# A change to a kernel

A Trainium2 kernel in raw Bass. Each change is traced through the code before it is run; then its result is given, and at the end why.

## The inputs

From the reference program:

~~~python
kernel_name = 'mk_adj_resnorm_d2_adj_r2_0d8848'
_drawn_inputs = setup_inputs
def setup_inputs(seed: int=0):
    np.random.seed(seed)
    _w = jnp.asarray
    def _rec_inputs():
        import jax
        import jax.numpy as jnp
        _gk = jax.random.key(seed)
        x = -0.0005207 + 1.001 * jax.random.normal(jax.random.fold_in(_gk, 1), (4096, 128), jnp.float32)
        _a = jax.random.bernoulli(jax.random.fold_in(_gk, 2), 0.00195312, (4096, 4096))
        _a = jnp.logical_or(_a, jnp.swapaxes(_a, -1, -2))
        _a = jnp.logical_or(_a, jnp.eye(4096, dtype=bool))
        _af = _a.astype(jnp.float32)
        _af = _af * jax.random.uniform(jax.random.fold_in(_gk, 3), (4096, 4096), jnp.float32, 0.05, 5.41998)
        adj = _af
        return (x, adj)
    x, adj = _rec_inputs()
    def _L0_gnn_setup():
        import jax, jax.numpy as jnp
        import numpy as np
        N = 4096
        C = 128
        key = jax.random.key(seed)
        k1, k2, k3 = jax.random.split(key, 3)
        x = jax.random.normal(k1, (N, C), dtype=jnp.float32)
        evals = jax.random.uniform(k2, (N,), dtype=jnp.float32)
        evecs = jax.random.normal(k3, (N, N), dtype=jnp.float32)
        t = jnp.ones((1,), dtype=jnp.float32)
        return {'x': x, 'evals': evals, 'evecs': evecs, 't': t}
    _L0_gnn_all = _L0_gnn_setup()
    _L0_gnn_in = {k: v for k, v in _L0_gnn_all.items() if k in ('evals', 't')}
    del _L0_gnn_all
    def _L1_gnn_setup():
        import jax, jax.numpy as jnp
        import numpy as np
        N = 4096
        F_IN = 128
        F_OUT = 128
        key = jax.random.key(seed)
        k1, k2, k3, k4 = jax.random.split(key, 4)
        x = jax.random.normal(k1, (N, F_IN), dtype=jnp.float32)
        adj = jax.random.uniform(k2, (N, N), dtype=jnp.float32)
        bound = 1.0 / np.sqrt(F_IN)
        W = jax.random.uniform(k3, (F_OUT, F_IN), minval=-bound, maxval=bound, dtype=jnp.float32)
        b = jax.random.uniform(k4, (F_OUT,), minval=-bound, maxval=bound, dtype=jnp.float32)
        return {'x': x, 'adj': adj, 'W': W, 'b': b}
    _L1_gnn_all = _L1_gnn_setup()
    _L1_gnn_in = {k: v for k, v in _L1_gnn_all.items() if k in ('W', 'b')}
    del _L1_gnn_all
    return {'x': x, 'adj': adj, 'L0_gnn_evals': _L0_gnn_in['evals'], 'L0_gnn_t': _L0_gnn_in['t'], 'L1_gnn_W': _L1_gnn_in['W'], 'L1_gnn_b': _L1_gnn_in['b']}
def setup_inputs(seed=0):
    import zlib
    import numpy as np
    out = dict(_drawn_inputs(seed))
    spreads = {}
    factors = {}
    for name, (base, spread) in spreads.items():
        noise = np.random.default_rng([zlib.crc32(name.encode()), seed]).standard_normal(out[name].shape)
        drawn = base * np.exp(spread * noise) if base else spread * noise
        out[name] = jnp.asarray(drawn.astype(out[name].dtype))
    for name, factor in factors.items():
        out[name] = (out[name] * factor).astype(out[name].dtype)
    return out
~~~

## The kernel

This version passes the check below. Lines that stand in the diff are not repeated here, as marked.

~~~python
import concourse.bass as bass
from concourse import mybir
from contextlib import ExitStack
def spectral_gcn_kernel(
    nc: bass.Bass,
    x: bass.AP,
    adj: bass.AP,
    adj_t: bass.AP,
    evals: bass.AP,
    t: bass.AP,
    w_t: bass.AP,
    b: bass.AP,
    out: bass.AP,
):
    fp32 = mybir.dt.float32
    fp32r = mybir.dt.float32r
    ALU = mybir.AluOpType
    ACT = mybir.ActivationFunctionType
    P = nc.NUM_PARTITIONS
    N, C = x.shape
    TILES = N // P
    BANKS = 8
# ... lines 23 to 39 stand in the diff
    with ctx:
        def sb(name, shape, dt=fp32):
            return ctx.enter_context(nc.sbuf_tensor(name, shape, dt))
# ... lines 43 to 56 stand in the diff
        evals_sb = sb("evals_sb", [P, TILES])
        t_sb = sb("t_sb", [P, 1])
        t_eff = sb("t_eff", [P, 1])
        decay = sb("decay", [P, TILES])
        coefs = sb("coefs", [P, TILES])
        row_parts = sb("row_parts", [P, TILES, HALVES])
        row_sum = sb("row_sum", [P, TILES])
        row_zero = sb("row_zero", [P, TILES])
        row_safe = sb("row_safe", [P, TILES])
        row_keep = sb("row_keep", [P, TILES])
        row_pow = sb("row_pow", [P, TILES])
        d_inv = sb("d_inv", [P, TILES])
        minus_half = sb("minus_half", [P, TILES])
        stats = sb("stats", [P, 2, GROUP, 6])
        moments = sb("moments", [P, 2, GROUP, 2])
        var_eps = sb("var_eps", [P, 2, GROUP])
        rstd = sb("rstd", [P, 2, GROUP])
# ... lines 74 to 82 stand in the diff
        stat_ready = sem("stat_ready")
        products_done = sem("products_done")
        constants_ready = sem("constants_ready")
        decay_step = sem("decay_step")
        coefs_ready = sem("coefs_ready")
        bank_done = sem("bank_done")
# ... lines 89 to 95 stand in the diff
        norm_step = sem("norm_step")
        var_ready = sem("var_ready")
        rstd_ready = sem("rstd_ready")
# ... lines 99 to 147 stand in the diff
            act.dma_start(t_sb[:, :], t.partition_broadcast(P)).then_inc(small_loaded, 16)
            act.dma_start(w_t_sb[:, :], w_t).then_inc(weights_loaded, 16)
# ... lines 150 to 171 stand in the diff
                for n, k in enumerate(turn_order(pas)):
# ... lines 173 to 215 stand in the diff
                pe.wait_ge(evacuated, c + 1)
                for m in range(GROUP):
                    cols = slice(m * P, (m + 1) * P)
                    if pas < 2:
                        mm = pe.transpose(psum[k][:, cols], evac[c % EVAC][:, cols], identity[:, :])
                    else:
                        mm = pe.matmul(psum[k][:, cols], evac[c % EVAC][:, cols], w_t_sb[:, :],
                                       start=True, stop=True)
                mm.then_inc(turned, 1)
            def last_products(pas):
                m = GROUP - 1
# ... lines 227 to 241 stand in the diff
                for n in range(BANKS - TURN_LAG, BANKS):
                    turn(pas, n)
            pe.wait_ge(constants_ready, 3)
# ... lines 245 to 255 stand in the diff
            pool.memset(minus_half[:, :], -0.5).then_inc(constants_ready, 1)
            pool.memset(identity[:, :], 0.0).then_inc(constants_ready, 1)
            pool.wait_ge(constants_ready, 2)
# ... lines 259 to 321 stand in the diff
        def _(dve):
            dve.wait_ge(small_loaded, 32)
# ... lines 324 to 338 stand in the diff
                steps[0] += 1
                dve.wait_ge(norm_step, steps[0])
            def row_stats(c, rows):
                s = c % 2
                for m in range(GROUP):
                    last = dve.bn_stats(stats[:, s, m, :], rows[:, m, :])
# ... lines 345 to 427 stand in the diff
    from concourse import mybir as _mybir
    from concourse.bass_utils import run_bass_kernel_spmd as _run
    x, adj = _np.asarray(inputs["x"]), _np.asarray(inputs["adj"])
    n, c = x.shape
    partitions = 128
    laid_out = {
        "x": x,
        "adj": adj,
        "adj_t": adj.T,
        "evals": _np.asarray(inputs["L0_gnn_evals"]).reshape(n // partitions, partitions).T,
        "t": _np.asarray(inputs["L0_gnn_t"]),
        "w_t": _np.asarray(inputs["L1_gnn_W"]).T,
        "b": _np.asarray(inputs["L1_gnn_b"]),
    }
    nc = _bacc.Bacc("TRN2", target_bir_lowering=False, num_devices=1)
    arrays, args = {}, []
    for name, a in laid_out.items():
        a = _np.ascontiguousarray(a)
        arrays[f"in_{name}_dram"] = a
        args.append(nc.dram_tensor(f"in_{name}_dram", a.shape, _mybir.dt.from_np(a.dtype), kind="ExternalInput").ap())
    args.append(nc.dram_tensor("out_0_dram", (n, c), _mybir.dt.float32, kind="ExternalOutput").ap())
    spectral_gcn_kernel(nc, *args)
    r = _run(nc, [arrays], core_ids=[0])
    return r.results[0]["out_0_dram"]
~~~

## The check

Each version is built for the chip and then run in the instruction-level simulator with its race detector on. The run must end, and the outputs must be finite and agree with the reference within bounds. A version can fail by a data race, a semaphore race, a deadlock, NaN or inf, wrong values, a read of memory that it has not written, or a refusal by the build. The simulator fills memory that was never written with NaN and refuses most reads of bytes that still belong to an earlier tile.

## Change 1, to the kernel above

~~~diff
--- before.py
+++ after.py
@@ -23,17 +23,19 @@
     BANK = N // BANKS
     GROUP = BANK // P
     GROUPS = TILES // GROUP
-    RAW = GROUP
+    RAW = 8
+    ROUNDS = TILES // RAW
     HALVES = 2
     HALF = N // HALVES
     HALF_BANKS = BANKS // HALVES
-    SPLIT = 4
+    UNITS = TILES * HALVES
+    HIGHS = 4
+    LOWS = 2
     STAT = GROUP
-    EVAC = 3
+    EVAC = 2
     TURN_LAG = 2
-    PEELED = BANKS // GROUP + 1
+    SPLITS_AT = (3, 7)
     EPS = 1e-5
-    LAST = TILES * HALVES
     x_v = x.rearrange("(t p) c -> p t c", p=P)
     out_v = out.rearrange("(t p) c -> p t c", p=P)
     ctx = ExitStack()
@@ -43,14 +45,13 @@
         def sem(name):
             return ctx.enter_context(nc.semaphore(name))
         raw = [sb(f"raw{s}", [P, N]) for s in range(RAW)]
-        high = [sb(f"high{s}", [P, HALF], fp32r) for s in range(SPLIT)]
-        low = [sb(f"low{s}", [P, HALF], fp32r) for s in range(SPLIT)]
+        high = [sb(f"high{s}", [P, HALF], fp32r) for s in range(HIGHS)]
+        low = [sb(f"low{s}", [P, HALF], fp32r) for s in range(LOWS)]
+        stat_row = [sb(f"stat_row{s}", [P, C]) for s in range(2)]
         stat_high = [sb(f"stat_high{s}", [P, C], fp32r) for s in range(STAT)]
         stat_low = [sb(f"stat_low{s}", [P, C], fp32r) for s in range(STAT)]
         nodes = sb("nodes", [P, TILES, C])
-        scaled = sb("scaled", [P, TILES, C])
         evac = [sb(f"evac{s}", [P, BANK]) for s in range(EVAC)]
-        result = [sb(f"result{s}", [P, GROUP, C]) for s in range(2)]
         identity = sb("identity", [P, P])
         w_t_sb = sb("w_t_sb", [C, C])
         bias_row = sb("bias_row", [P, C])
@@ -74,9 +75,10 @@
         psum = [ctx.enter_context(nc.psum_tensor(f"bank{k}", [P, BANK], fp32)) for k in range(BANKS)]
         x_loaded = sem("x_loaded")
         x_rest_loaded = sem("x_rest_loaded")
-        half_loaded = sem("half_loaded")
+        x_back = [sem(f"x_back{s}") for s in range(2)]
         small_loaded = sem("small_loaded")
         weights_loaded = sem("weights_loaded")
+        half_loaded = sem("half_loaded")
         raw_loaded = [sem(f"raw_loaded{s}") for s in range(RAW)]
         high_ready = sem("high_ready")
         low_ready = sem("low_ready")
@@ -89,7 +91,6 @@
         evacuated = sem("evacuated")
         turned = sem("turned")
         bank_read = sem("bank_read")
-        scaled_ready = sem("scaled_ready")
         row_step = sem("row_step")
         row_pow_ready = sem("row_pow_ready")
         d_inv_ready = sem("d_inv_ready")
@@ -99,49 +100,47 @@
         normed = sem("normed")
         bias_added = sem("bias_added")
         result_ready = sem("result_ready")
-        stored = [sem(f"stored{s}") for s in range(2)]
+        stored = sem("stored")
         block = ctx.enter_context(nc.Block())
         def first_tile(pas):
             return RAW if pas == 1 else 0
-        def raw_round(pas, g):
-            return (g + 1, g + 1 + GROUPS, g + 2 * GROUPS)[pas]
         def turn_order(pas):
             first = first_tile(pas + 1) // GROUP
             return [first] + [k for k in range(BANKS) if k != first]
-        def groups(engine, start, end, body):
-            with engine.Fori(start, end) as g:
-                for m in range(GROUP):
-                    body(g, m)
+        def tiles_of(k):
+            return slice(k * GROUP, (k + 1) * GROUP)
+        def loop(engine, start, end, tiles, body):
+            with engine.Fori(start, end) as i:
+                for m in range(tiles):
+                    body(i, m, i * tiles + m)
+        def peeled(start, end, tiles, body):
+            for j in range(start, end):
+                body(j // tiles, j % tiles, j)
         @block.sync
         def _(sp):
-            def load(source, pas, g, m, row):
-                if not (pas == 0 and isinstance(g, int) and g == 0):
-                    sp.wait_ge(low_ready, (g * GROUP + (pas * TILES + m - RAW + 1)) * HALVES)
+            def load(source, pas, m, j, row):
+                sp.wait_ge(low_ready, (j + (pas * TILES - RAW + 1)) * HALVES)
                 sp.dma_start(raw[m][:, :], source[bass.ds(row, P), :]).then_inc(raw_loaded[m], 16)
-            sp.dma_start(nodes[:, 0:GROUP, :], x_v[:, 0:GROUP, :]).then_inc(x_loaded, 16)
+            sp.dma_start(nodes[:, tiles_of(0), :], x_v[:, tiles_of(0), :]).then_inc(x_loaded, 16)
             sp.dma_start(raw[0][:, 0:HALF], adj[0:P, 0:HALF]).then_inc(half_loaded, 16)
             sp.dma_start(raw[0][:, HALF:N], adj[0:P, HALF:N]).then_inc(raw_loaded[0], 16)
-            load(adj, 0, 0, 1, P)
-            sp.dma_start(nodes[:, GROUP:TILES, :], x_v[:, GROUP:TILES, :]).then_inc(x_rest_loaded, 16)
-            for m in range(2, GROUP):
-                load(adj, 0, 0, m, m * P)
-            with sp.Fori(1, GROUPS) as g:
-                for m in range(GROUP):
-                    load(adj, 0, g, m, (g * GROUP + m) * P)
-            with sp.Fori(0, GROUPS - 1) as g:
-                for m in range(GROUP):
-                    load(adj_t, 1, g, m, (g * GROUP + m + RAW) * P)
-            for m in range(GROUP):
-                load(adj_t, 1, GROUPS - 1, m, m * P)
-            with sp.Fori(1, GROUPS) as g:
-                for m in range(GROUP):
-                    load(adj_t, 2, g, m, (g * GROUP + m) * P)
+            for m in range(1, RAW):
+                if m == 3:
+                    sp.dma_start(nodes[:, GROUP:TILES, :], x_v[:, GROUP:TILES, :]).then_inc(x_rest_loaded, 16)
+                sp.dma_start(raw[m][:, :], adj[m * P:(m + 1) * P, :]).then_inc(raw_loaded[m], 16)
+            loop(sp, 1, ROUNDS, RAW, lambda i, m, j: load(adj, 0, m, j, j * P))
+            loop(sp, 0, ROUNDS - 1, RAW, lambda i, m, j: load(adj_t, 1, m, j, (j + RAW) * P))
+            for m in range(RAW):
+                load(adj_t, 1, m, TILES - RAW + m, m * P)
+            sp.wait_ge(stat_ready, 2 * TILES)
+            retained = slice(0, RAW)
+            sp.dma_start(nodes[:, retained, :], x_v[:, retained, :]).then_inc(x_back[0], 16)
+            sp.dma_start(nodes[:, RAW:TILES, :], x_v[:, RAW:TILES, :]).then_inc(x_back[1], 16)
+            loop(sp, 1, ROUNDS, RAW, lambda i, m, j: load(adj_t, 2, m, j, j * P))
             for k in range(BANKS):
                 sp.wait_ge(result_ready, k + 1)
-                sp.dma_start(out_v[:, k * GROUP:(k + 1) * GROUP, :], result[k % 2][:, :, :])\
-                    .then_inc(stored[k % 2], 16)
-            for s in range(2):
-                sp.wait_ge(stored[s], 16 * BANKS // 2)
+                sp.dma_start(out_v[:, tiles_of(k), :], nodes[:, tiles_of(k), :]).then_inc(stored, 16)
+            sp.wait_ge(stored, 16 * BANKS)
         @block.scalar
         def _(act):
             act.dma_start(evals_sb[:, :], evals).then_inc(small_loaded, 16)
@@ -150,22 +149,22 @@
             act.dma_start(bias_row[:, :], b.partition_broadcast(P)).then_inc(weights_loaded, 16)
             act.wait_ge(decay_step, 2)
             act.activation(coefs[:, :], decay[:, :], ACT.Exp).then_inc(coefs_ready, 1)
-            def split_high(pas, g, m):
-                very_first = pas == 0 and isinstance(g, int) and g == 0
+            def split_high(pas, i, m, j):
+                very_first = pas == 0 and isinstance(j, int)
+                filled = (1, 1 + ROUNDS, 2 * ROUNDS)[pas] + i
                 for h in range(HALVES):
-                    if very_first and m == 0 and h == 0:
+                    if very_first and j == 0 and h == 0:
                         act.wait_ge(half_loaded, 16)
                     else:
-                        act.wait_ge(raw_loaded[m], 16 * raw_round(pas, g))
-                    u = (g * GROUP + (pas * TILES + m)) * HALVES + h
-                    slot = (m * HALVES + h) % SPLIT
-                    if not (very_first and m * HALVES + h < SPLIT):
-                        act.wait_ge(products_done, u - (SPLIT - 1))
+                        act.wait_ge(raw_loaded[m], 16 * filled)
+                    slot = (m * HALVES + h) % HIGHS
+                    u = (j + pas * TILES) * HALVES + h
+                    if not (very_first and u < HIGHS):
+                        act.wait_ge(products_done, u - (HIGHS - 1))
                     piece = raw[m][:, h * HALF:(h + 1) * HALF]
                     if pas == 0:
                         act.activation(high[slot][:, :], piece, ACT.Copy,
-                                       accum_out=row_parts[:, bass.ds(g * GROUP + m, 1), h])\
-                            .then_inc(high_ready, 1)
+                                       accum_out=row_parts[:, bass.ds(j, 1), h]).then_inc(high_ready, 1)
                     else:
                         act.activation(high[slot][:, :], piece, ACT.Copy).then_inc(high_ready, 1)
             def evacuate(pas):
@@ -173,43 +172,41 @@
                     c = pas * BANKS + n
                     h, behind = divmod(n, HALF_BANKS)
                     if behind == HALF_BANKS - 1:
-                        act.wait_ge(products_done, (pas + 1) * LAST - HALVES + h + 1)
+                        act.wait_ge(products_done, (pas + 1) * UNITS - HALVES + h + 1)
                     else:
                         act.wait_ge(bank_done, (pas * HALVES + h) * (HALF_BANKS - 1) + behind + 1)
                     if c >= EVAC:
                         act.wait_ge(turned, c - EVAC + 1)
                     act.activation(evac[c % EVAC][:, :], psum[k][:, :], ACT.Copy).then_inc(evacuated, 1)
-            for m in range(GROUP):
-                split_high(0, 0, m)
-            groups(act, 1, GROUPS, lambda g, m: split_high(0, g, m))
+            peeled(0, RAW, RAW, lambda i, m, j: split_high(0, i, m, j))
+            loop(act, 1, ROUNDS, RAW, lambda i, m, j: split_high(0, i, m, j))
             for pas in (1, 2):
-                split_high(pas, 0, 0)
+                split_high(pas, 0, 0, 0)
                 evacuate(pas - 1)
-                for m in range(1, GROUP):
-                    split_high(pas, 0, m)
-                groups(act, 1, GROUPS, lambda g, m: split_high(pas, g, m))
+                peeled(1, RAW, RAW, lambda i, m, j: split_high(pas, i, m, j))
+                loop(act, 1, ROUNDS, RAW, lambda i, m, j: split_high(pas, i, m, j))
             evacuate(2)
         @block.tensor
         def _(pe):
             def product(k, stationary, part, start=False, stop=False):
                 cols = slice((k % HALF_BANKS) * BANK, (k % HALF_BANKS + 1) * BANK)
                 return pe.matmul(psum[k][:, :], stationary[:, :], part[:, cols], start=start, stop=stop)
-            def products(pas, g, m, first=False):
-                pe.wait_ge(stat_ready, g * GROUP + (pas * TILES + m + 1))
+            def products(pas, m, j, first=False):
+                pe.wait_ge(stat_ready, j + (pas * TILES + 1))
                 for h in range(HALVES):
-                    u = (g * GROUP + (pas * TILES + m)) * HALVES + h
-                    slot = (m * HALVES + h) % SPLIT
+                    u = (j + pas * TILES) * HALVES + h
+                    high_slot, low_slot = (m * HALVES + h) % HIGHS, (m * HALVES + h) % LOWS
                     banks = range(h * HALF_BANKS, (h + 1) * HALF_BANKS)
                     if first and pas:
                         pe.wait_ge(bank_read, (pas - 1) * BANKS + (h + 1) * HALF_BANKS)
                     pe.wait_ge(high_ready, u + 1)
                     for k in banks:
-                        product(k, stat_low[m], high[slot], start=first)
+                        product(k, stat_low[m], high[high_slot], start=first)
                     for k in banks:
-                        product(k, stat_high[m], high[slot])
+                        product(k, stat_high[m], high[high_slot])
                     pe.wait_ge(low_ready, u + 1)
                     for k in banks:
-                        mm = product(k, stat_high[m], low[slot])
+                        mm = product(k, stat_high[m], low[low_slot])
                     mm.then_inc(products_done, 1)
             def turn(pas, n):
                 k, c = turn_order(pas)[n], pas * BANKS + n
@@ -227,15 +224,15 @@
                 pe.wait_ge(stat_ready, (pas + 1) * TILES)
                 for n, k in enumerate(turn_order(pas)):
                     h = n // HALF_BANKS
-                    slot = (m * HALVES + h) % SPLIT
-                    u = (pas + 1) * LAST - HALVES + h
+                    high_slot, low_slot = (m * HALVES + h) % HIGHS, (m * HALVES + h) % LOWS
+                    u = (pas + 1) * UNITS - HALVES + h
                     if n % HALF_BANKS == 0:
                         pe.wait_ge(high_ready, u + 1)
-                    product(k, stat_low[m], high[slot])
-                    product(k, stat_high[m], high[slot])
+                    product(k, stat_low[m], high[high_slot])
+                    product(k, stat_high[m], high[high_slot])
                     if n % HALF_BANKS == 0:
                         pe.wait_ge(low_ready, u + 1)
-                    mm = product(k, stat_high[m], low[slot], stop=True)
+                    mm = product(k, stat_high[m], low[low_slot], stop=True)
                     mm.then_inc(products_done if n % HALF_BANKS == HALF_BANKS - 1 else bank_done, 1)
                     if n >= TURN_LAG:
                         turn(pas, n - TURN_LAG)
@@ -245,11 +242,9 @@
             for pas in range(3):
                 if pas == 2:
                     pe.wait_ge(weights_loaded, 32)
-                for m in range(GROUP):
-                    products(pas, 0, m, first=(m == 0))
-                groups(pe, 1, GROUPS - 1, lambda g, m: products(pas, g, m))
-                for m in range(GROUP - 1):
-                    products(pas, GROUPS - 1, m)
+                peeled(0, GROUP, GROUP, lambda i, m, j: products(pas, m, j, first=(j == 0)))
+                loop(pe, 1, GROUPS - 1, GROUP, lambda i, m, j: products(pas, m, j))
+                peeled(TILES - GROUP, TILES - 1, GROUP, lambda i, m, j: products(pas, m, j))
                 last_products(pas)
         @block.gpsimd
         def _(pool):
@@ -259,63 +254,67 @@
             pool.affine_select(out=identity[:, :], in_=identity[:, :], compare_op=ALU.not_equal, fill=1.0,
                                base=0, pattern=[[-1, P]], channel_multiplier=1)\
                 .then_inc(constants_ready, 1)
-            def split_stationary(pas, g, m):
-                source = nodes if pas == 0 else scaled
-                tile = g * GROUP + (m + first_tile(pas))
-                q = g * GROUP + (pas * TILES + m)
+            def split_stationary(pas, m, j):
+                q = j + pas * TILES
+                tile = j + first_tile(pas)
                 if isinstance(tile, int):
                     tile %= TILES
-                rows = source[:, bass.ds(tile, 1), :].rearrange("p a c -> p (a c)")
+                rows = nodes[:, bass.ds(tile, 1), :]
+                flat = rows.rearrange("p a c -> p (a c)")
                 pool.wait_ge(x_loaded, 16)
-                if not (pas == 0 and isinstance(g, int) and g == 0):
+                if not (isinstance(j, int) and q < STAT):
                     pool.wait_ge(products_done, (q - (STAT - 1)) * HALVES)
-                pool.tensor_copy(stat_high[m][:, :], rows)
+                if pas == 2:
+                    pool.tensor_tensor(stat_row[m % 2][:, :].unsqueeze(1), rows,
+                                       d_inv[:, bass.ds(tile, 1)].unsqueeze(2).broadcast_to([P, 1, C]), ALU.mult)
+                    pool.drain()
+                    flat = stat_row[m % 2][:, :]
+                pool.tensor_copy(stat_high[m][:, :], flat)
                 pool.drain()
-                pool.tensor_tensor(stat_low[m][:, :], rows, stat_high[m][:, :].bitcast(fp32), ALU.subtract)\
+                pool.tensor_tensor(stat_low[m][:, :], flat, stat_high[m][:, :].bitcast(fp32), ALU.subtract)\
                     .then_inc(stat_ready, 1)
             def rstds(c):
                 pool.wait_ge(var_ready, c + 1)
+                pool.tensor_scalar(var_eps[:, c % 2, :], moments[:, c % 2, :, 1], EPS, None, ALU.add)
+                pool.drain()
                 pool.tensor_tensor(rstd[:, c % 2, :], var_eps[:, c % 2, :], minus_half[:, 0:GROUP], ALU.pow)\
                     .then_inc(rstd_ready, 1)
-            def scale_rows(k):
-                tiles = slice(k * GROUP, (k + 1) * GROUP)
-                pool.wait_ge(normed, k + 1)
-                pool.tensor_tensor(scaled[:, tiles, :], nodes[:, tiles, :],
-                                   d_inv[:, tiles].unsqueeze(2).broadcast_to([P, GROUP, C]), ALU.mult)\
-                    .then_inc(scaled_ready, 1)
-                pool.wait_ge(scaled_ready, k + 1)
+            def add_bias(group):
+                pool.drain()
+                rows = nodes[:, bass.ds(group * GROUP, GROUP), :]
+                pool.tensor_tensor(rows, rows, bias_row[:, :].unsqueeze(1).broadcast_to([P, GROUP, C]), ALU.add)\
+                    .then_inc(bias_added, 1)
             pool.wait_ge(x_loaded, 16)
-            for m in range(GROUP):
-                split_stationary(0, 0, m)
+            peeled(0, GROUP, GROUP, lambda i, m, j: split_stationary(0, m, j))
             pool.wait_ge(x_rest_loaded, 16)
-            groups(pool, 1, GROUPS, lambda g, m: split_stationary(0, g, m))
+            loop(pool, 1, GROUPS, GROUP, lambda i, m, j: split_stationary(0, m, j))
             pool.wait_ge(bank_read, 1)
-            for m in range(GROUP):
-                split_stationary(1, 0, m)
+            peeled(0, GROUP, GROUP, lambda i, m, j: split_stationary(1, m, j))
+            pool.wait_ge(bank_read, BANKS)
+            loop(pool, 1, GROUPS - RAW // GROUP, GROUP, lambda i, m, j: split_stationary(1, m, j))
             pool.wait_ge(row_step, 4)
             pool.tensor_tensor(row_pow[:, :], row_safe[:, :], minus_half[:, :], ALU.pow).then_inc(row_pow_ready, 1)
-            pool.wait_ge(bank_read, BANKS)
-            groups(pool, 1, GROUPS - 1, lambda g, m: split_stationary(1, g, m))
-            for m in range(GROUP):
-                split_stationary(1, GROUPS - 1, m)
+            peeled(TILES - RAW, TILES, GROUP, lambda i, m, j: split_stationary(1, m, j))
             pool.wait_ge(d_inv_ready, 1)
             rstds(0)
-            scale_rows(0)
-            for m in range(GROUP):
-                split_stationary(2, 0, m)
+            pool.wait_ge(normed, 1)
+            peeled(0, GROUP, GROUP, lambda i, m, j: split_stationary(2, m, j))
+            pool.wait_ge(weights_loaded, 32)
+            add_bias(0)
             for k in range(1, BANKS):
                 rstds(k)
-                scale_rows(k)
+                pool.wait_ge(normed, k + 1)
                 tile = k + GROUP - 1
-                split_stationary(2, tile // GROUP, tile % GROUP)
-            for tile in range(BANKS + GROUP - 1, PEELED * GROUP):
-                split_stationary(2, tile // GROUP, tile % GROUP)
-            pool.wait_ge(weights_loaded, 32)
-            for k in range(BANKS):
-                rows = nodes[:, k * GROUP:(k + 1) * GROUP, :]
-                pool.tensor_tensor(rows, rows, bias_row[:, :].unsqueeze(1).broadcast_to([P, GROUP, C]), ALU.add)\
-                    .then_inc(bias_added, 1)
-            groups(pool, PEELED, GROUPS, lambda g, m: split_stationary(2, g, m))
+                split_stationary(2, tile % GROUP, tile)
+                if tile % GROUP == GROUP - 1:
+                    add_bias(tile // GROUP)
+            start = (BANKS + GROUP - 1) // GROUP
+            peeled(BANKS + GROUP - 1, (start + 1) * GROUP, GROUP, lambda i, m, j: split_stationary(2, m, j))
+            add_bias(start)
+            with pool.Fori(start + 1, GROUPS) as i:
+                for m in range(GROUP):
+                    split_stationary(2, m, i * GROUP + m)
+                add_bias(i)
             for k in range(BANKS):
                 rstds(BANKS + k)
         @block.vector
@@ -324,15 +323,17 @@
             dve.tensor_scalar(t_eff[:, :], t_sb[:, :], 1e-8, -1.0, ALU.max, ALU.mult).then_inc(decay_step, 1)
             dve.wait_ge(decay_step, 1)
             dve.tensor_scalar(decay[:, :], evals_sb[:, :], t_eff[:, 0:1], None, ALU.mult).then_inc(decay_step, 1)
-            def split_low(pas, g, m, h):
-                u = (g * GROUP + (pas * TILES + m)) * HALVES + h
-                slot = (m * HALVES + h) % SPLIT
+            def split_low(pas, m, j, h):
+                u = (j + pas * TILES) * HALVES + h
+                high_slot, low_slot = (m * HALVES + h) % HIGHS, (m * HALVES + h) % LOWS
                 dve.wait_ge(high_ready, u + 1)
-                dve.tensor_tensor(low[slot][:, :], raw[m][:, h * HALF:(h + 1) * HALF],
-                                  high[slot][:, :].bitcast(fp32), ALU.subtract).then_inc(low_ready, 1)
-            def split_tile(pas, g, m):
+                if not (isinstance(j, int) and u < LOWS):
+                    dve.wait_ge(products_done, u - (LOWS - 1))
+                dve.tensor_tensor(low[low_slot][:, :], raw[m][:, h * HALF:(h + 1) * HALF],
+                                  high[high_slot][:, :].bitcast(fp32), ALU.subtract).then_inc(low_ready, 1)
+            def split_tile(pas, m, j):
                 for h in range(HALVES):
-                    split_low(pas, g, m, h)
+                    split_low(pas, m, j, h)
             steps = [0]
             def step_done(instruction):
                 instruction.then_inc(norm_step, 1)
@@ -345,83 +346,72 @@
                 step_done(last)
                 for m in range(GROUP):
                     last = dve.bn_aggr(moments[:, s, m, :], stats[:, s, m, :])
-                step_done(last)
-                dve.tensor_scalar(var_eps[:, s, :], moments[:, s, :, 1], EPS, None, ALU.add)\
-                    .then_inc(var_ready, 1)
-            def normalise(c, rows, to):
+                last.then_inc(var_ready, 1)
+            def normalise(c, rows):
                 s = c % 2
                 dve.wait_ge(rstd_ready, c + 1)
                 for m in range(GROUP):
-                    last = dve.tensor_scalar(to[:, m, :], rows[:, m, :], moments[:, s, m, 0:1],
+                    last = dve.tensor_scalar(rows[:, m, :], rows[:, m, :], moments[:, s, m, 0:1],
                                              rstd[:, s, m:m + 1], ALU.subtract, ALU.mult)
                 return last
             def bank(k):
                 return psum[k][:, :].rearrange("p (m c) -> p m c", m=GROUP)
-            def bank_tiles(k):
-                return slice(k * GROUP, (k + 1) * GROUP)
-            groups(dve, 0, GROUPS, lambda g, m: split_tile(0, g, m))
-            split_tile(1, 0, 0)
+            def node_rows(k):
+                return nodes[:, tiles_of(k), :]
+            peeled(0, RAW, RAW, lambda i, m, j: split_tile(0, m, j))
+            loop(dve, 1, ROUNDS, RAW, lambda i, m, j: split_tile(0, m, j))
             dve.wait_ge(coefs_ready, 1)
+            dve.wait_ge(stat_ready, TILES)
             for n, k in enumerate(turn_order(0)):
-                tiles = bank_tiles(k)
                 dve.wait_ge(turned, n + 1)
-                dve.tensor_tensor(scaled[:, tiles, :], bank(k),
-                                  coefs[:, tiles].unsqueeze(2).broadcast_to([P, GROUP, C]), ALU.mult)\
+                dve.tensor_tensor(node_rows(k), bank(k),
+                                  coefs[:, tiles_of(k)].unsqueeze(2).broadcast_to([P, GROUP, C]), ALU.mult)\
                     .then_inc(bank_read, 1)
-            for m in range(1, GROUP):
-                split_tile(1, 0, m)
+                if n in SPLITS_AT:
+                    split_low(1, 0, 0, SPLITS_AT.index(n))
+            peeled(1, RAW, RAW, lambda i, m, j: split_tile(1, m, j))
             dve.tensor_tensor(row_sum[:, :], row_parts[:, :, 0], row_parts[:, :, 1], ALU.add).then_inc(row_step, 1)
             dve.wait_ge(row_step, 1)
             dve.tensor_scalar(row_zero[:, :], row_sum[:, :], 0.0, None, ALU.is_equal).then_inc(row_step, 1)
             dve.tensor_scalar(row_keep[:, :], row_sum[:, :], 0.0, None, ALU.not_equal).then_inc(row_step, 1)
             dve.wait_ge(row_step, 3)
             dve.tensor_tensor(row_safe[:, :], row_sum[:, :], row_zero[:, :], ALU.add).then_inc(row_step, 1)
-            groups(dve, 1, GROUPS, lambda g, m: split_tile(1, g, m))
+            loop(dve, 1, ROUNDS, RAW, lambda i, m, j: split_tile(1, m, j))
             dve.wait_ge(row_pow_ready, 1)
             dve.tensor_tensor(d_inv[:, :], row_pow[:, :], row_keep[:, :], ALU.mult).then_inc(d_inv_ready, 1)
-            split_tile(2, 0, 0)
-            def add_bank(k):
-                rows = nodes[:, bank_tiles(k), :]
-                dve.wait_ge(turned, BANKS + k + 1)
-                dve.tensor_tensor(rows, bank(k), rows, ALU.add).then_inc(bank_read, 1)
-            add_bank(0)
-            dve.wait_ge(bank_read, BANKS + 1)
-            row_stats(0, nodes[:, bank_tiles(0), :])
-            for k in range(1, BANKS):
-                add_bank(k)
-                if k == 2:
-                    normalise(0, nodes[:, bank_tiles(0), :], nodes[:, bank_tiles(0), :]).then_inc(normed, 1)
+            dve.wait_ge(x_back[0], 16)
+            for n, k in enumerate(turn_order(1)):
+                if n == RAW // GROUP:
+                    dve.wait_ge(x_back[1], 16)
+                dve.wait_ge(turned, BANKS + n + 1)
+                dve.tensor_tensor(node_rows(k), bank(k), node_rows(k), ALU.add).then_inc(bank_read, 1)
+                if n == 0:
+                    dve.wait_ge(bank_read, BANKS + 1)
+                    row_stats(0, node_rows(0))
+                if n == 2:
+                    normalise(0, node_rows(0)).then_inc(normed, 1)
+                if n in SPLITS_AT:
+                    split_low(2, 0, 0, SPLITS_AT.index(n))
             dve.wait_ge(bank_read, 2 * BANKS)
-            for tile in range(1, PEELED * GROUP):
-                split_low(2, tile // GROUP, tile % GROUP, 0)
-                if tile < BANKS:
-                    row_stats(tile, nodes[:, bank_tiles(tile), :])
-                split_low(2, tile // GROUP, tile % GROUP, 1)
-                if tile < BANKS:
-                    rows = nodes[:, bank_tiles(tile), :]
-                    normalise(tile, rows, rows).then_inc(normed, 1)
-            groups(dve, PEELED, GROUPS, lambda g, m: split_tile(2, g, m))
-            def last_sums(k):
-                rows = scaled[:, bank_tiles(k), :]
-                dve.wait_ge(turned, 2 * BANKS + k + 1)
-                for m in range(GROUP):
-                    tile = k * GROUP + m
-                    last = dve.scalar_tensor_tensor(out=rows[:, m, :], in0=bank(k)[:, m, :],
-                                                    scalar=d_inv[:, tile:tile + 1], in1=nodes[:, tile, :],
-                                                    op0=ALU.mult, op1=ALU.add)
-                step_done(last)
-                row_stats(BANKS + k, rows)
-            def last_rows(k):
-                if k >= 2:
-                    dve.wait_ge(stored[k % 2], 16 * (k // 2))
-                normalise(BANKS + k, scaled[:, bank_tiles(k), :], result[k % 2][:, :, :])\
-                    .then_inc(result_ready, 1)
+            for j in range(1, BANKS):
+                split_low(2, j, j, 0)
+                row_stats(j, node_rows(j))
+                split_low(2, j, j, 1)
+                normalise(j, node_rows(j)).then_inc(normed, 1)
+            loop(dve, 1, ROUNDS, RAW, lambda i, m, j: split_tile(2, m, j))
             dve.wait_ge(bias_added, BANKS)
-            for k in range(BANKS):
-                last_sums(k)
+            for k in range(BANKS + 1):
+                if k < BANKS:
+                    dve.wait_ge(turned, 2 * BANKS + k + 1)
+                    for m in range(GROUP):
+                        tile = k * GROUP + m
+                        last = dve.scalar_tensor_tensor(out=nodes[:, tile, :], in0=bank(k)[:, m, :],
+                                                        scalar=d_inv[:, tile:tile + 1], in1=nodes[:, tile, :],
+                                                        op0=ALU.mult, op1=ALU.add)
+                    step_done(last)
+                    row_stats(BANKS + k, node_rows(k))
                 if k:
-                    last_rows(k - 1)
-            last_rows(BANKS - 1)
+                    normalise(BANKS + k - 1, node_rows(k - 1)).then_inc(result_ready, 1)
 def kernel(**inputs):
     import numpy as _np
     import concourse.bacc as _bacc
~~~

### Trace

1. Inventory, in the diff's order.
   - Constants: RAW 8, ROUNDS 4, UNITS 64, HIGHS 4, LOWS 2, EVAC 2, SPLITS_AT (3, 7).
   - Buffers: `raw` has eight slots, `low` two, `evac` two. `stat_row` is new. `scaled` and `result` are gone.
   - Semaphores: `x_back[0..1]` are new, `stored` is now single, `scaled_ready` is gone.
   - SP: loads in rounds of eight, x fetched again into `nodes`, stores taken from `nodes`.
   - ACT: `filled` counts, HIGHS slots. PE: separate high and low slots.
   - Pool: stationary from `nodes`, multiplied by `d_inv` in pass 2. The EPS add moves here, and the bias is added group by group.
   - DVE: `low` waits on products, bank results land in `nodes`, splits sit inside the turns, normalising is in place.

2. Does SBUF hold it? Bytes per partition: raw 131072, high 32768, low 16384 (180224). stat_row 1024, stat_high and stat_low 4096, nodes 16384, evac 4096 (205824). identity, w_t_sb, bias_row 1536 (207360). evals, decay, coefs 384, t and t_eff 8, row_parts 256, five row arrays 640, d_inv and minus_half 256, stats 192, moments 64, var_eps and rstd 64 (209224). The Trainium skill's SBUF page gives about 208 KiB usable. That leaves about 3,600, enough for small padding.

3. Raw slots. Pass 0 fills each slot 4 times (half of tile 0 also counts on `half_loaded`), pass 1 four times, pass 2 three times. `filled = (1, 1 + ROUNDS, 2 * ROUNDS)[pas] + i` gives 1..4, 5..8 and 8..11. Value 8 in pass 2 names the retained tiles 0..7, which pass 1 loads last at positions 24..31.
   Overwrite waits: pass 0 j=8 waits `low_ready` 2 (tile 0). Pass 1 j=0 waits 50 (units 48, 49, slot 0). Pass 1 j=24 waits 98. Pass 2 j=8 waits 130 (units 128, 129). Each is the slot's previous user, and DVE's subtraction follows ACT's read through `high_ready`. At most one transfer per `raw_loaded[m]` is in flight.

4. Do the slot numbers agree between engines? ACT and DVE use m=j%8, PE m=j%4. For j=5, h=1: 11%4=3 and 3%4=3; modulo 2 both give 1. For j=31 the high slots are 2 and 3, low slots 0 and 1, equal to `last_products` with m=3. They agree.

5. `low` reuse: unit u waits `products_done` u-1, so units through u-2 are finished, which is the last reader. The exemption `u < LOWS` covers units 0 and 1 only. `high` waits u-3, which covers u-4. Stationary q waits (q-3)*2, so q-4 is done: q=32 waits 58.

6. Does the first pass boundary lock? DVE ends pass 0 with unit 63, needing products 62. ACT issues units 64 and 65 (products 61, 62), then evacuates. c=2 waits `turned` 1; PE makes turn 0 after n=2's products, with evacuated 1 already met. DVE takes turns 1..4, then `split_low(1, 0, 0, 0)`: high_ready 65 was met before evacuation, and products 63 comes at PE n=3. Turn n=7 precedes unit 65, which needs products 64. PE's next pass waits bank_read 4, then 8. Order [2,0,1,3,...] makes the first four reads banks 0..3. No cycle.

7. `nodes` as pass 1's source. DVE writes after `dve.wait_ge(stat_ready, TILES)`, so pool's reads and both x loads are behind it. Pool starts after bank_read 1, which is bank 2, tiles 8..11, matching `first_tile(1)` = 8. It waits for BANKS before tiles 12..31, and `tile %= TILES` turns 32..39 (positions 24..31) into tiles 0..7. Correct stationaries.

8. Can the x refetch overtake a reader? SP waits `stat_ready` 64, after pool's last pass 1 read, and pool had seen all bank_read increments. DVE waits `x_back[0]` before banks 0 and 1 (tiles 0..7), `x_back[1]` at n=2. Each transfer has its own semaphore. Pool reaches 64 with products 120, after `row_step` 4, which DVE gives early in pass 1; SP is not stuck.

9. Norm statistics. `bn_aggr` increments `var_ready`; pool adds EPS, drains, raises to the power. Both operands are in SBUF, so PSUM is not touched by pool. `moments` for c+2 is written only after normalise(c), which waited `rstd_ready`. The removed DVE step wait guarded the moved EPS add; normalise now gets its ordering from `rstd_ready`. The final loop runs row_stats(8+k) after normalise(8+k-2), so two slots suffice.

10. Second boundary. Pool waits d_inv_ready, given by DVE before its bank additions. At n=0 row_stats(0) gives var_ready 1, at n=2 normalise(0) needs rstd_ready 1. Pool needs nothing more for it. Unit 128 needs high_ready 129, from raw count 8, and products 127. Both arrive.

11. Interleaving of j=1..7. DVE j=1 needs products 129 and 130, thus stationary tile 0, prepared after `normed` 1. Pool then adds bias 0 and computes rstds(1). Stationary tile k+3 waits normed k+1 and products (64+k)*2, tile k-1 complete. DVE at j=k already needs that. DVE at j=5 needs tile 4, available once normed is 2. At j=7 it needs tile 6, available after normed 4. No cycle appears.

12. Are stationary rows read normalised and before the bias? Tile 4 is group 1, normed 2. Tile 8 is group 2 at k=5, normed 6. `add_bias(1)` comes at tile 7, `add_bias(2)` after tile 11, the loop covers groups 3..7. Each comes after its four reads and a drain. Total 8, equal to the wait for BANKS.

13. `stat_row[m % 2]`: written, drained, read twice. The slot returns two tiles later, with the intermediate tile's drains between. The shapes are [P,1,C] on all three operands. The Trainium skill warns that consecutive Pool instructions are no barrier between cores, but each core works its own partitions here and drains stand at the dependences.

14. Output. After `bias_added` 8, DVE combines one PSUM input with `nodes` in place, waits its step, takes statistics, and normalises group k-1 in place. `result_ready` k+1 precedes the store of group k, and nothing rewrites it. Eight stores share `stored`, but the only wait is the full 128, so partial counts do not matter.

15. Evacuation with two slots: c waits `turned` c-1, so turn c-2 has read evac[c%2]. PE lags two turns and never needs evacuation c before turn c-2, so this does not lock.

16. Weighing. No fault was found in counts, slots, order or space. The riskiest new access is the x refetch over `nodes`, closed by `sp.wait_ge(stat_ready, 2 * TILES)` and the two `x_back` waits. What remains is the builder's handling of the register expressions and the pool `tensor_scalar`. The forecast is a pass.

Verdict before the run: it passes the check (chance of passing: 88 in 100).

### Result

The version passed the check.

## Why change 1 passed

A near version deadlocked:

~~~text
DeadlockException: Deadlock detected!
simulate(): machine quiescent with 8 timeline(s) still parked — deadlock:
  Core 0: DVE waits for PE, PE waits for PL, PL waits for DVE.
  The program has branches, so an instruction said to be still to come may never run.
  Core 0: DVE is stuck at I-3168 (TensorTensor, kernel.py:332): products_done (Sem118) is 72 and must be >= 73. PE I-1706 (Matmult, kernel.py:193) would add 1, but comes 12 instructions after I-3919, where PE is stuck; 39 more instructions would add to it.
[cut]
~~~

From that version to this one:

~~~diff
--- before.py
+++ after.py
@@ -48,5 +48,5 @@
         high = [sb(f"high{s}", [P, HALF], fp32r) for s in range(HIGHS)]
         low = [sb(f"low{s}", [P, HALF], fp32r) for s in range(LOWS)]
-        stat_row = sb("stat_row", [P, C])
+        stat_row = [sb(f"stat_row{s}", [P, C]) for s in range(2)]
         stat_high = [sb(f"stat_high{s}", [P, C], fp32r) for s in range(STAT)]
         stat_low = [sb(f"stat_low{s}", [P, C], fp32r) for s in range(STAT)]
@@ -266,8 +266,8 @@
                     pool.wait_ge(products_done, (q - (STAT - 1)) * HALVES)
                 if pas == 2:
-                    pool.tensor_tensor(stat_row[:, :].unsqueeze(1), rows,
+                    pool.tensor_tensor(stat_row[m % 2][:, :].unsqueeze(1), rows,
                                        d_inv[:, bass.ds(tile, 1)].unsqueeze(2).broadcast_to([P, 1, C]), ALU.mult)
                     pool.drain()
-                    flat = stat_row[:, :]
+                    flat = stat_row[m % 2][:, :]
                 pool.tensor_copy(stat_high[m][:, :], flat)
                 pool.drain()
@@ -291,8 +291,8 @@
             pool.wait_ge(bank_read, 1)
             peeled(0, GROUP, GROUP, lambda i, m, j: split_stationary(1, m, j))
+            pool.wait_ge(bank_read, BANKS)
+            loop(pool, 1, GROUPS - RAW // GROUP, GROUP, lambda i, m, j: split_stationary(1, m, j))
             pool.wait_ge(row_step, 4)
             pool.tensor_tensor(row_pow[:, :], row_safe[:, :], minus_half[:, :], ALU.pow).then_inc(row_pow_ready, 1)
-            pool.wait_ge(bank_read, BANKS)
-            loop(pool, 1, GROUPS - RAW // GROUP, GROUP, lambda i, m, j: split_stationary(1, m, j))
             peeled(TILES - RAW, TILES, GROUP, lambda i, m, j: split_stationary(1, m, j))
             pool.wait_ge(d_inv_ready, 1)
~~~

The fragile place is pass 1, where `low` now has two slots. `split_low` therefore waits `products_done` of `u - (LOWS - 1)`, so DVE depends on PE, and PE on Pool's stationaries. DVE gives `row_step` 4 only after `peeled(1, RAW, ...)`, tiles 1..7.

This version puts `loop(pool, 1, GROUPS - RAW // GROUP, ...)`, j = 4..23, before `pool.wait_ge(row_step, 4)`. Unit 79, the last one before `row_step`, needs products 78, hence stationaries up to j = 6, which Pool issues without waiting for DVE's row sums. The later stationaries, j = 24..31, stand after a `row_step` that does not depend on them. The other difference between the versions, the second `stat_row` slot, is used only in pass 2 and plays no part in this deadlock.

The near version had the wait first. Its DVE needed `products_done` 73, so u = 74, that is j = 5, h = 0. The count 72 covers tiles through j = 3. The 73rd needs stationary j = 4, which stood behind the wait. This matches the message's ring DVE, PE, PL. The instructions' roles at I-3168 and I-3919 are read from the counts; the message as printed shows no instruction at which PL is stuck.

The starting kernel had the same wait order, but its `split_low` waited only `high_ready`, and its row sums came after tiles 1..3, whose stationaries were peeled before the wait. The deciding rule, an in-order wait ring, comes from the code and the message.

The trace in hindsight. The forecast rests on steps 3 to 15 finding no broken count, but the real risk was barely tested. Step 8 says `row_step` 4 is what "DVE gives early in pass 1" and uses it only to clear SP. It never asks which stationaries DVE's tiles 1..7 need before that increment, nor whether Pool issues them before its own wait. The answer is stationaries through j = 6, against a Pool loop covering j = 4..23. Step 6 traced the boundary ring only up to unit 65. The result settles step 16's doubts about the register expressions and Pool's `tensor_scalar` for the build and simulator; a chip run is not run. Step 2's padding doubt is settled for the build.

To carry over. When a change cuts a buffer's slots and adds a wait for its readers, recount each one-off handshake placed between loops: list what the signalling engine must finish first, and check that the waiting engine has already issued everything that work needs.
